# A change to a kernel

A Trainium2 kernel in raw Bass. Each change is traced through the code before it is run; then its result is given, and at the end why.

## The inputs

The reference program's inputs, by name, type and shape:

~~~text
L0_attn_x: float32 [8, 512, 512]
L0_attn_w_attn: float32 [512, 1536]
L0_attn_b_attn: float32 [1536]
L0_attn_w_proj: float32 [512, 512]
L0_attn_b_proj: float32 [512]
L0_ffn_w_fc: float32 [2048, 512]
L0_ffn_w_proj: float32 [512, 2048]
~~~

## The kernel

This version passes the check below. Parts that the changes do not touch are left out, as marked.

~~~python
import numpy as np
from contextlib import ExitStack
import concourse.bass as bass
from concourse import mybir
BATCHES, T, E, HEADS = 8, 512, 512, 16
HD = E // HEADS
F = 4 * E
PARTS = 128
TB = T // PARTS
EC = E // PARTS
FC = F // PARTS
VW = 2 * HD + 1
# ... lines 13 to 30 left out
PAIRS = FC // 2
# ... lines 32 to 35 left out
PAIR2_AT = {h: PAIRS + h - 4 for h in range(4, 4 + PAIRS)}
# ... lines 37 to 44 left out
def general_plan(prev, here, nxt, setup):
# ... lines 46 to 55 left out
    if here:
        for name, n in (("v", 0), ("oT", 0), ("oT", 1), ("proj", 0), ("oT", 2), ("proj", 1), ("oT", 3),
                        ("proj", 2), ("proj", 3), ("v", 1), ("x2T", 0), ("v", 2), ("x2T", 1), ("v", 3),
                        ("x2T", 2), ("x2T", 3)):
# ... lines 60 to 75 left out
def score_base(j):
    return 0 if isinstance(j, int) and j < 0 else 3 * EARLY + 3 * (2 * HEADS - len(STEP_MAX)) * j
def general_base(j):
    if isinstance(j, int) and j <= 0:
        return 0 if j < 0 else N_FIRST
    if isinstance(j, int) and j == BATCHES:
        return N_FIRST + N_SETUP + N_USUAL * (BATCHES - 2) + N_NO_NEXT
    return N_USUAL * j + (N_FIRST + N_SETUP - N_USUAL)
def general_bank(j, k):
    at = general_base(j) if isinstance(j, int) else N_FIRST + N_SETUP
    return (at + k) % 3
assert N_USUAL % 3 == 0 and len(FIRST_MAX) + PAIRS_BEFORE == EARLY
def need(eng, semaphore, count):
    if not isinstance(count, int) or count > 0:
        eng.wait_ge(semaphore, count)
def build(nc, x, w_attn, b_attn, w_proj, b_proj, w_fc, w_down, rope, out):
# ... lines 92 to 98 left out
    with ExitStack() as ctx:
        def sb(name, shape, dt):
            return ctx.enter_context(nc.sbuf_tensor(name, shape, dt))
        def sem(name):
            return ctx.enter_context(nc.semaphore(name))
        wa = sb("wa", [PARTS, 2, EC, 3 * E], f16)
        wp = sb("wp", [PARTS, 2, EC, E], f16)
        t1T = sb("t1T", [PARTS, EC, F], f16)
        t2T = sb("t2T", [PARTS, FC, E], f16)
        c_sum = sb("c_sum", [PARTS, E], f32)
        qk_bias = sb("qk_bias", [PARTS, 2 * EC], f32)
# ... lines 110 to 112 left out
        ones16 = sb("ones16", [PARTS, PARTS], f16)
        ones32 = sb("ones32", [PARTS, PARTS], f32)
        ident32 = sb("ident32", [PARTS, PARTS], f32)
        ident16 = sb("ident16", [PARTS, PARTS], f16)
        identb = sb("identb", [PARTS, PARTS], bf16)
        mask_b = sb("mask_b", [PARTS, PARTS], bf16)
        mask_rows = sb("mask_rows", [PARTS, T], f32)
        mhalf = sb("mhalf", [PARTS, TB], f32)
        qk = sb("qk", [PARTS, 2, HEADS, T], f16)
        v_sb = sb("v_sb", [PARTS, TB, HEADS, VW], f16)
        qkn = sb("qkn", [PARTS, 2, 4, T], f16)
        hT = sb("hT", [PARTS, 2, FC, T], f16)
        xT = sb("xT", [PARTS, 2, EC, T], f16)
        x2T = sb("x2T", [PARTS, 2, EC, T], f16)
        xo = sb("xo", [PARTS, TB, E], f32)
        xn = sb("xn", [PARTS, 2, E], f32)
        x1 = sb("x1", [PARTS, TB, E], f32)
        probs = sb("probs", [PARTS, 2, 2, 1280], f16)
        acc = sb("acc", [PARTS, T], f32)
        acc_add = sb("acc_add", [PARTS, T], f32)
        oA = sb("oA", [PARTS, TB, HD], f32)
        r_sum = sb("r_sum", [PARTS, TB], f32)
        mx = sb("mx", [PARTS, PARTS], f32)
        m_f = sb("m_f", [HEADS * TB, PARTS], f32)
        m_half = sb("m_half", [HEADS * TB, 2, PARTS], f16)
        bn = sb("bn", [PARTS, 4, TB, 6], f32)
        mv = sb("mv", [PARTS, 4, TB, 2], f32)
        veps = sb("veps", [PARTS, 4, TB], f32)
        negm = sb("negm", [PARTS, 4, TB], f32)
        rstd = sb("rstd", [PARTS, 4, TB], f32)
        shift = sb("shift", [PARTS, 4, TB], f32)
        h_negm = sb("h_negm", [PARTS, TB], f32)
        h_msq = sb("h_msq", [PARTS, TB], f32)
        h_var = sb("h_var", [PARTS, TB], f32)
        e_fin = sb("e_fin", [PARTS, TB], f32)
        spare = sb("spare", [PARTS, 1], f32)
        gs = sb("gs", [PARTS, 2 * EC], f32)
        gt = sb("gt", [PARTS, 2], f32)
        gam = sb("gam", [PARTS, 2], f32)
        theta = sb("theta", [PARTS, 2, 2], f32)
        g_sq = sb("g_sq", [PARTS, 2], f32)
        c_fin = sb("c_fin", [PARTS, 1], f32)
        LX, LP, L1, LF = range(4)
        PIECES = EC
        len_piece = FC * E // PIECES
        stage = hT[:, :, :, :].rearrange("p a c t -> p (a c t)").bitcast(f32)
        wa_in = stage[:, 0:EC * 3 * E].rearrange("p (c n) -> p c n", c=EC)
        y_sb = stage[:, 0:2 * E].rearrange("p (r e) -> p r e", r=2)
        xres = stage[:, 2 * E:6 * E].rearrange("p (b e) -> p b e", b=TB)
        oT = hT[:, 1, 8:12, :].rearrange("p c t -> p (c t)").rearrange(
            "p (r a c t) -> p r a c t", r=2, a=2, c=EC)
        temp = qk[:, :, :, :].rearrange("p a h t -> p (a h t)").bitcast(f32)
        rot1 = temp[:, 0:2048].rearrange("p (r n) -> p r n", r=2)
        rot2 = temp[:, 2048:4096].rearrange("p (r n) -> p r n", r=2)
        b_row, b_r1, b_r2 = (temp[0:1, 4096 + 1024 * i:5120 + 1024 * i] for i in range(3))
        vb_in, pb_in = temp[:, 7168:7680], temp[:, 7680:8192]
        rope_sb = probs[:, 0, :, :].rearrange("p a n -> p (a n)").bitcast(f32)[:, 0:2 * E]
        m_stage = acc[:, 0:PARTS]
        t16 = acc_add[:, :].bitcast(f16).rearrange("p (r e) -> p r e", r=2)
        below = acc[:, :].bitcast(f16).rearrange("p (r e) -> p r e", r=2)
        x2T_junk = x2T[:, 0, :, :].rearrange("p c t -> p (c t)")
        score = [ctx.enter_context(nc.psum_tensor(f"score{i}", [PARTS, 512], f32)) for i in range(3)]
        gen = [ctx.enter_context(nc.psum_tensor(f"gen{i}", [PARTS, 512], f32)) for i in range(3)]
        pv = ctx.enter_context(nc.psum_tensor("pv", [PARTS, 512], f32))
        down = ctx.enter_context(nc.psum_tensor("down", [PARTS, 512], f32))
        SQ_STEPS = 3 * FC
        H_SUM, H_SQ = 264, 268
        x_in, xres_in = sem("x_in"), sem("xres_in")
        wv_in, wp_in, rope_in, rows_in = sem("wv_in"), sem("wp_in"), sem("rope_in"), sem("rows_in")
        wqk_in = [sem(f"wqk_in{c}") for c in range(EC)]
        wfc_in, wdown_in = ([sem(f"{n}{i}") for i in range(PIECES)] for n in ("wfc_in", "wdown_in"))
        stacked = [sem(f"stacked{g}") for g in range(4)]
        shift_rows = sem("shift_rows")
        stored = [sem(f"stored{i}") for i in range(2)]
        consts, rows_zero, ident_copy, k_rows = (
            sem(n) for n in ("consts", "rows_zero", "ident_copy", "k_rows"))
        wv_hi, wp_hi, rot_cross, rot_step, rot_done, wqk_hi = (
            sem(n) for n in ("wv_hi", "wp_hi", "rot_cross", "rot_step", "rot_done", "wqk_hi"))
        w_low, w_ready, bias_step, bias_cols = (sem(n) for n in ("w_low", "w_ready", "bias_step", "bias_cols"))
        tern_half2 = sem("tern_half2")
        g_sums, g_step, g_total, tern_half, tern_ready, sign_full, sign_drained = (
            sem(n) for n in ("g_sums", "g_step", "g_total", "tern_half", "tern_ready", "sign_full", "sign_drained"))
        c_full, c_ready = sem("c_full"), sem("c_ready")
        g_full, g_drained = sem("g_full"), sem("g_drained")
        s_full, s_drained = sem("s_full"), sem("s_drained")
        pv_full, pv_drained = sem("pv_full"), sem("pv_drained")
        down_full, down_drained = sem("down_full"), sem("down_drained")
        hsum_full, hsq_full = sem("hsum_full"), sem("hsq_full")
        xn_ready, xT_hi, v_hi, qk_hi, h_full, exp_full = (
            sem(n) for n in ("xn_ready", "xT_hi", "v_hi", "qk_hi", "h_full", "exp_full"))
        gelu_done = sem("gelu_done")
        oT_hi, y_copied, xb_ready, xn2_ready, x2T_hi, fin_ready = (
            sem(n) for n in ("oT_hi", "y_copied", "xb_ready", "xn2_ready", "x2T_hi", "fin_ready"))
        m_neg, m_hi, o_sums, o_recip, o_ready, x1_ready = (
            sem(n) for n in ("m_neg", "m_hi", "o_sums", "o_recip", "o_ready", "x1_ready"))
        bn_done = [sem(f"bn_done{i}") for i in range(4)]
        mv_done = [sem(f"mv_done{i}") for i in range(4)]
        ln_terms = [sem(f"ln_terms{i}") for i in range(4)]
        h_step, h_terms = sem("h_step"), sem("h_terms")
        ln_pow = [sem(f"ln_pow{i}") for i in range(4)]
        ln_ready = [sem(f"ln_ready{i}") for i in range(4)]
        sq_step, out_ready = sem("sq_step"), sem("out_ready")
        signs = down[:, :].bitcast(f16)
        def block_at(s, tb):
            if s == tb:
                return PARTS * s
            return 512 + (PARTS * (tb - 1) if s == 0 else 384 if s == 2 else 512 + PARTS * (tb - 2))
        SCORE_W = (512, 512, 256)
        usual = (True, True, True, False)
        first = [(-1, False, False, True, False), (0, False, True, True, True), (1, *usual)]
        last = [(BATCHES - 1, True, True, False, False), (BATCHES, True, False, False, False)]
        def run(eng, iteration):
            for j, *what in first:
                iteration(j, *what)
            with eng.Fori(2, BATCHES - 1) as j:
# ... lines 228 to 230 left out
        block = ctx.enter_context(nc.Block())
        @block.sync
        def _(sp):
# ... lines 234 to 237 left out
            for c in range(EC):
# ... lines 239 to 245 left out
            for i in PIECE_ORDER:
# ... lines 247 to 249 left out
                sp.dma_start(stage[:, len_piece * i:len_piece * (i + 1)].rearrange("p (u d) -> p u d", u=per),
# ... lines 251 to 255 left out
            def iteration(j, prev, here, nxt, setup):
                G, g0 = general_plan(prev, here, nxt, setup), general_base(j)
                S, s0 = score_plan(here, nxt), score_base(j)
                if nxt and here:
                    row = TB * (j + 1) if isinstance(j, int) else sp.snap(TB * (j + 1))
                    need(sp, xn_ready, TB * (j + 1))
                    if not setup:
                        sp.wait_ge(g_full, g0 - AFTER_O)
                    sp.dma_start(xo[:, :, :], x_v[:, bass.ds(row, TB), :]).then_inc(x_in, 16)
                def load_down(i):
                    sp.wait_ge(tern_ready, FC // PIECES * (i + 1))
                    sp.dma_start(stage[:, len_piece * i:len_piece * (i + 1)], w_down[PARTS * i:PARTS * (i + 1), :]
                                 ).then_inc(wdown_in[i], 16)
                if setup:
# ... lines 270 to 276 left out
                if setup:
                    load_down(PIECES - 1)
                def store(tb):
                    row = TB * (j - 1) + tb if isinstance(j, int) else sp.snap(TB * (j - 1) + tb)
# ... lines 281 to 295 left out
                for g in range(4):
                    if g == 3 and here:
                        if prev:
                            sp.wait_ge(down_full, TB * j)
                        if setup:
                            sp.wait_ge(tern_ready, 2 * FC)
                        row = TB * j if isinstance(j, int) else sp.snap(TB * j)
# ... lines 303 to 311 left out
        @block.tensor
        def _(pe):
            pe.wait_ge(consts, CONSTS)
            pe.wait_ge(ident_copy, 3)
            def bias_columns():
                pe.wait_ge(bias_step, 4)
                for i in range(2 * EC):
                    mm = nc.tensor.matmul(down[:, i:i + 1], b_r1[:, PARTS * i:PARTS * (i + 1)], ones32[0:1, 0:1],
                                          start=True, stop=True)
                mm.then_inc(bias_cols, 1)
            def gamma_total(m):
                pe.wait_ge(g_step, 5 * m + 1)
                if m:
                    pe.wait_ge(sign_drained, PAIRS)
                nc.tensor.matmul(down[:, m:m + 1], ones32[:, :], gt[:, m:m + 1], start=True, stop=True
                                 ).then_inc(g_total, 1)
            def sign_turn(pair):
                if pair:
                    pe.wait_ge(sign_drained, pair)
                pe.wait_ge(tern_ready, 2 * pair + 2)
                for k in range(2):
                    for c in range(EC):
                        at = E * k + PARTS * c
                        mm = nc.tensor.transpose(signs[:, at:at + PARTS], t16[:, k, PARTS * c:PARTS * (c + 1)],
                                                 ident16[:, :])
                mm.then_inc(sign_full, 1)
            def iteration(j, prev, here, nxt, setup):
                G, g0 = general_plan(prev, here, nxt, setup), general_base(j)
                S, s0 = score_plan(here, nxt), score_base(j)
                def claim(name, n):
                    k = G[name, n]
                    need(pe, g_drained, g0 + k - 2)
                    return gen[general_bank(j, k)]
                def drained(name, n):
                    pe.wait_ge(g_drained, g0 + G[name, n] + 1)
                def claim_score(use, i):
                    need(pe, s_drained, s0 + S[use] + i - 2)
                    return score[i]
                def turn(bank, block, n=EC):
                    for c in range(n):
                        mm = nc.tensor.transpose(bank[:, PARTS * c:PARTS * (c + 1)], block(c), ident32[:, :])
                    return mm
                def products(bank, pairs, start=True, stop=True):
                    for n, (a, b) in enumerate(pairs):
                        mm = nc.tensor.matmul(bank[:, :], a, b, start=(start and n == 0),
                                              stop=(stop and n == len(pairs) - 1))
                    return mm
                def up(u):
                    bank = claim("up", u)
                    cols = slice(PARTS * u, PARTS * (u + 1))
                    products(bank, [(t1T[:, c, cols], x2T[:, HI, c, :]) for c in range(EC)], stop=False)
                    if u == 0:
                        pe.wait_ge(g_drained, g0)
                    products(bank, [(t1T[:, c, cols], x2T[:, LO, c, :]) for c in range(EC)], start=False
                             ).then_inc(g_full, 1)
                def hidden_sums(u):
                    drained("up", u)
                    for half in (HI, LO):
                        for tb in range(TB):
                            first, final = u == 0 and half == HI, u == FC - 1 and half == LO
                            mm = nc.tensor.matmul(pv[:, H_SUM + tb:H_SUM + tb + 1],
                                                  hT[:, half, u, PARTS * tb:PARTS * (tb + 1)], ones16[:, 0:1],
                                                  start=first and tb == 0, stop=final, skip_group_check=True)
                    if u == FC - 1:
                        mm.then_inc(hsum_full, 1)
                def square_sums():
                    pe.wait_ge(sq_step, SQ_STEPS * j if here else SQ_STEPS * (j - 1) + FC - 1)
                    for tb in range(TB):
                        mm = nc.tensor.matmul(pv[:, H_SQ + tb:H_SQ + tb + 1], acc[:, PARTS * tb:PARTS * (tb + 1)],
                                              ones32[:, 0:1], start=True, stop=True)
                    mm.then_inc(hsq_full, 1)
                def ffn_down(tb, part):
                    if part == 0:
                        need(pe, down_drained, TB * (j - 1) + tb)
                    for u in range(4 * part, 4 * part + 4):
                        for half in (HI, LO):
                            mm = nc.tensor.matmul(down[:, :], hT[:, half, u, PARTS * tb:PARTS * (tb + 1)], t2T[:, u, :],
                                                  start=(u == 0 and half == HI), stop=(u == FC - 1 and half == LO))
                    if part == 3:
                        mm.then_inc(down_full, 1)
                def max_pass(u, ahead=0, in_general=False):
                    if u % 4 == 0:
                        pe.wait_ge(stacked[u // 4], 192 * (j + ahead + 1))
                    for i, tbs in enumerate(((3,), (0, 2), (1,))):
                        if in_general:
                            bank = claim("next max", 3 * u + i)
                        else:
                            bank = claim_score(("next max" if ahead else "max", u), i)
                        at = 0
                        for tb in tbs:
                            n = PARTS * (tb + 1)
                            mm = nc.tensor.matmul(bank[:, at:at + n], qk[0:96, 0, u, PARTS * tb:PARTS * (tb + 1)],
                                                  qk[0:96, 1, u, 0:n], start=(at == 0), stop=True,
                                                  skip_group_check=True)
                            at += n
                        mm.then_inc(g_full if in_general else s_full, 1)
                def scores(h):
                    def part(bank, at, s, t0, t1, start):
                        return nc.tensor.matmul(bank[:, at:at + t1 - t0], qk[0:98, 1, h, PARTS * s:PARTS * (s + 1)],
                                                qk[0:98, 0, h, t0:t1], start=start, stop=True, skip_group_check=True)
                    if h == 0:
                        pe.wait_ge(k_rows, 16)
                        pe.wait_ge(shift_rows, 32 * (j + 1))
                    bank = claim_score(("scores", h), 0)
                    nc.tensor.matmul(bank[:, :].rearrange("p (b t) -> p b t", b=TB), identb[:, :],
                                     mask_b[:, :].unsqueeze(1).to_broadcast([PARTS, TB, PARTS]),
                                     start=True, stop=False, skip_group_check=True)
                    for s in range(TB):
                        mm = part(bank, PARTS * s, s, PARTS * s, PARTS * (s + 1), False)
                    mm.then_inc(s_full, 1)
                    bank = claim_score(("scores", h), 1)
                    part(bank, 0, 0, PARTS, T, True)
                    part(bank, 384, 2, 3 * PARTS, T, False).then_inc(s_full, 1)
                    bank = claim_score(("scores", h), 2)
                    part(bank, 0, 1, 2 * PARTS, T, True).then_inc(s_full, 1)
# ... lines 427 to 439 left out
                def x_turn(tb):
                    pe.wait_ge(xn_ready, TB * (j + 1) + tb + 1)
                    bank = claim("xT", tb)
                    turn(bank, lambda c: xn[:, tb % 2, PARTS * c:PARTS * (c + 1)]).then_inc(g_full, 1)
                def values(tb):
# ... lines 445 to 449 left out
                    products(bank, [(xT[:, a, c, rows], wa[:, b, c, cols]) for c in range(EC)
                                    for a, b in ((HI, HI), (HI, LO), (LO, HI))] + [(lift[:, :], v_bias[:, :])]
                             ).then_inc(g_full, 1)
                def queries_keys(g, which):
# ... lines 454 to 457 left out
                    products(bank, [(wa[:, a, c, cols], xT[:, b, c, :]) for c in range(EC)
                                    for a, b in ((HI, HI), (HI, LO), (LO, HI))]).then_inc(g_full, 1)
                def o_turn(tb):
# ... lines 461 to 463 left out
                    turn(bank, lambda c: xo[:, tb, PARTS * c:PARTS * (c + 1)]).then_inc(g_full, 1)
                def project(tb):
                    if setup and tb == 0:
# ... lines 467 to 469 left out
                    products(bank, [(lift[:, :], p_bias[:, :])] + [(oT[:, tb % 2, HI, c, :], wp[:, b, c, :])
                                                                  for c in range(EC) for b in (HI, LO)], stop=False)
                    drained("oT", tb)
                    products(bank, [(oT[:, tb % 2, LO, c, :], wp[:, HI, c, :]) for c in range(EC)], start=False
                             ).then_inc(g_full, 1)
                def x2_turn(tb):
                    pe.wait_ge(xn2_ready, TB * j + tb + 1)
                    bank = claim("x2T", tb)
                    turn(bank, lambda c: xn[:, tb % 2, PARTS * c:PARTS * (c + 1)]).then_inc(g_full, 1)
                for u in range(FC):
# ... lines 480 to 493 left out
                    if setup and u in PAIR_AT:
                        sign_turn(PAIR_AT[u])
# ... lines 496 to 499 left out
                    ffn_down(0, 1)
                    hidden_sums(FC - 2)
                    hidden_sums(FC - 1)
                if here:
                    scores(0)
                if prev:
                    ffn_down(0, 2)
                    ffn_down(0, 3)
                    if not here:
                        square_sums()
                if nxt and not here:
                    pe.wait_ge(w_low, 2)
                    for tb in range(TB):
                        values(tb)
                    pe.wait_ge(w_low, 2 + EC)
                for h in range(HEADS):
                    if nxt and h in QK_AT:
                        queries_keys(*QK_AT[h])
                        if not here and QK_AT[h] == (0, 0):
                            bias_columns()
                        if not here and h in FIRST_MAX:
                            max_pass(FIRST_MAX[h], 1)
                        if not here and QK_AT[h] == (3, 1):
                            gamma_total(0)
                    pieces = DOWN_AT.get(h, ()) if prev else ()
                    if h:
                        for tb, part in pieces:
                            ffn_down(tb, part)
                    if here:
                        if h + 1 < HEADS:
                            scores(h + 1)
                        elif nxt:
# ... lines 532 to 542 stand in the diff
                    for pair in range(PAIRS_BEFORE):
                        max_pass(len(FIRST_MAX) + pair, 1)
                        sign_turn(pair)
                if here:
                    if nxt:
                        max_pass(LATE_MAX, 1)
                    o_turn(0)
                    o_turn(1)
                    project(0)
                    o_turn(2)
                    project(1)
                    o_turn(3)
                    project(2)
                    project(3)
                    if setup:
                        pe.wait_ge(sign_drained, 2 * PAIRS)
                        for u in range(FC):
                            mm = nc.tensor.matmul(down[:, :], ones16[:, :], t2T[:, u, :], start=(u == 0),
                                                  stop=(u == FC - 1))
                        mm.then_inc(c_full, 1)
                    if nxt:
                        values(1)
                    x2_turn(0)
                    if nxt:
                        values(2)
                    x2_turn(1)
                    if nxt:
                        values(3)
                    x2_turn(2)
                    x2_turn(3)
            run(pe, iteration)
        @block.scalar
        def _(act):
# ... lines 576 to 579 left out
            def iteration(j, prev, here, nxt, setup):
                G, g0 = general_plan(prev, here, nxt, setup), general_base(j)
# ... lines 582 to 609 left out
                def queries_keys(g, which):
# ... lines 611 to 615 left out
                    high(qkn[:, g % 2, 1 + which, :], bank[:, :], bias=qk_bias[:, EC * which + g:EC * which + g + 1]
# ... lines 617 to 619 left out
                        act.wait_ge(s_full, s0 + S["scores", h] + i + 1)
                        nc.scalar.activation(probs[:, h % 2, HI, 512 * i:512 * i + n], score[i][:, 0:n], ACT.Exp,
                                             scale=1.0 / S_UP)
                        nc.scalar.activation(score[i][:, 0:n], score[i][:, 0:n], ACT.Exp, scale=1.0 / S_UP
                                             ).then_inc(exp_full, 1)
                def final(tb):
                    act.wait_ge(ln_ready[LF], TB * (j - 1) + tb + 1)
                    nc.scalar.activation(xn[:, tb % 2, :], xn[:, tb % 2, :], ACT.Identity, bias=shift[:, LF, tb:tb + 1],
                                         scale=rstd[:, LF, tb:tb + 1]).then_inc(fin_ready, 1)
                def o_turned(tb):
                    high(oT[:, tb % 2, HI, :, :], blocks(filled("oT", tb))).then_inc(oT_hi, 1)
                def copy_y(tb):
                    bank = filled("proj", tb)
                    need(act, x1_ready, TB * j + tb - 1)
                    nc.scalar.activation(y_sb[:, tb % 2, :], bank[:, :], ACT.Copy).then_inc(y_copied, 1)
                def residual(tb):
                    if tb == 0:
                        act.wait_ge(xres_in, 16 * (j + 1))
                    act.wait_ge(ln_ready[LP], TB * j + tb + 1)
                    nc.scalar.activation(xres[:, tb, :], xres[:, tb, :], ACT.Identity, bias=shift[:, LP, tb:tb + 1]
                                         ).then_inc(xb_ready, 1)
                def normalise2(tb):
                    if tb < 2 and prev:
                        act.wait_ge(stored[tb], 16 * 2 * j)
                    act.wait_ge(ln_ready[L1], TB * j + tb + 1)
                    nc.scalar.activation(xn[:, tb % 2, :], x1[:, tb, :], ACT.Identity, bias=shift[:, L1, tb:tb + 1],
                                         scale=rstd[:, L1, tb:tb + 1]).then_inc(xn2_ready, 1)
                def x2_turned(tb):
                    high(x2T[:, HI, :, PARTS * tb:PARTS * (tb + 1)], blocks(filled("x2T", tb))).then_inc(x2T_hi, 1)
                def magnitudes(m, loaded, i):
                    act.wait_ge(loaded[i], 16)
                    done = PIECES + i if m else PIECE_ORDER.index(i)
                    n = PIECES * m + i
                    if done:
                        act.wait_ge(g_sums, done)
                    nc.scalar.activation(x2T_junk, stage[:, len_piece * i:len_piece * (i + 1)], ACT.Abs,
                                         accum_out=gs[:, n:n + 1]).then_inc(g_sums, 1)
                def sign_turned(pair):
                    act.wait_ge(sign_full, pair + 1)
                    if pair < PAIRS:
                        at = 2 * PARTS * pair
                        dst = t1T[:, :, at:at + 2 * PARTS].rearrange("p c (k t) -> p k c t", k=2)
                        src = signs.rearrange("p (k c t) -> p k c t", k=2, c=EC)
                    else:
                        c, half = divmod(pair - PAIRS, 2)
                        dst = t2T[:, 8 * half:8 * half + 8, PARTS * c:PARTS * (c + 1)]
                        src = signs.rearrange("p (c t) -> p c t", t=PARTS)
                    nc.scalar.activation(dst, src, ACT.Copy).then_inc(sign_drained, 1)
                if prev:
                    act.wait_ge(g_step, 12)
                for u in range(FC):
                    if prev:
                        hidden(u)
                    if setup and u in PAIR_AT:
                        sign_turned(PAIR_AT[u])
                    if setup and u >= FC - PIECES + 1:
                        magnitudes(1, wdown_in, u - (FC - PIECES + 1))
                    if nxt and u == X_NORM_AT:
                        act.wait_ge(ln_ready[LX], j + 2)
                        normalise(0)
                        normalise(1)
                    if nxt and u in X_AT:
                        if X_AT[u] == 0:
                            if not here:
                                act.wait_ge(wv_in, 16)
                                high(wa[:, HI, :, 2 * E:3 * E], wa_in[:, :, 2 * E:3 * E], scale=W_UP
                                     ).then_inc(wv_hi, 1)
                        x_turned(X_AT[u])
                        if X_AT[u] + 2 < TB:
                            normalise(X_AT[u] + 2)
                if here:
                    exponents(0)
                if nxt and not here:
                    for c in range(EC):
# ... lines 694 to 696 left out
                for h in range(HEADS):
# ... lines 698 to 707 left out
                    if setup and h == 0:
                        magnitudes(1, wdown_in, PIECES - 1)
                    if setup and h in PAIR2_AT:
                        sign_turned(PAIR2_AT[h])
                    if prev and h in FINISH_AT:
                        final(FINISH_AT[h])
                if nxt and not here:
                    for pair in range(PAIRS_BEFORE):
                        sign_turned(pair)
# ... lines 717 to 750 left out
        @block.vector
        def _(dve):
# ... lines 753 to 771 left out
            def value_weights():
                dve.wait_ge(wv_hi, 1)
                for c in range(EC):
# ... lines 775 to 788 left out
            def biases():
                dve.wait_ge(bias_step, 3)
                dve.wait_ge(rot_cross, 2 * EC + 2)
                V.tensor_tensor(b_r1, b_r1, b_r2, ALU.add).then_inc(bias_step, 1)
            def bias_ready():
                dve.wait_ge(bias_cols, 1)
                V.tensor_scalar(qk_bias[:, :], down[:, 0:2 * EC], W_UP, None, ALU.mult).then_inc(w_ready, 1)
            def projection_weights():
                dve.wait_ge(wp_hi, 1)
                for c in range(EC):
# ... lines 799 to 801 left out
            def iteration(j, prev, here, nxt, setup):
                G, g0 = general_plan(prev, here, nxt, setup), general_base(j)
                S, s0 = score_plan(here, nxt), score_base(j)
                def bank_of(name, n):
                    return gen[general_bank(j, G[name, n])]
                def blocks(bank, n=PARTS):
                    return bank[:, :].rearrange("p (c t) -> p c t", t=n)
                def magnitude(m):
                    dve.wait_ge(g_sums, PIECES * (m + 1))
                    V.tensor_reduce(gt[:, m:m + 1], gs[:, PIECES * m:PIECES * (m + 1)], AX.X, ALU.add
                                    ).then_inc(g_step, 1)
                def thresholds(m):
                    s0 = 1 + 5 * m
                    dve.wait_ge(g_total, m + 1)
                    V.tensor_scalar(gam[:, m:m + 1], down[:, m:m + 1], 1.0 / (F * E), None, ALU.mult
                                    ).then_inc(g_step, 1)
                    dve.wait_ge(g_step, s0 + 1)
                    V.tensor_scalar(theta[:, m, 0:1], gam[:, m:m + 1], EPS_BIT, 0.5, ALU.add, ALU.mult
                                    ).then_inc(g_step, 1)
                    V.tensor_scalar(theta[:, m, 1:2], gam[:, m:m + 1], EPS_BIT, -0.5, ALU.add, ALU.mult
                                    ).then_inc(g_step, 1)
                    V.tensor_tensor(g_sq[:, m:m + 1], gam[:, m:m + 1], gam[:, m:m + 1], ALU.mult).then_inc(g_step, 1)
                    dve.wait_ge(g_step, s0 + 4)
                    if m == 1:
                        V.reciprocal(g_sq[:, 0:1], g_sq[:, 1:2]).then_inc(g_step, 1)
                        dve.wait_ge(g_step, s0 + 5)
                        V.tensor_scalar(c_fin[:, :], g_sq[:, 0:1], EPS_LN, None, ALU.mult).then_inc(g_step, 1)
                        dve.wait_ge(g_step, s0 + 6)
                def ternary(pair):
                    for k in range(2):
                        m, u = divmod(2 * pair + k, FC)
                        if m == 0 and k == 1:
                            if pair:
                                dve.wait_ge(tern_ready, 2 * pair)
                            V.tensor_scalar(below[:, 1, :], stage[:, E * u:E * (u + 1)], theta[:, 0, 1:2], None,
                                            ALU.is_lt).then_inc(tern_half2, 1)
                            dve.wait_ge(tern_half2, pair + 1)
                        else:
                            dve.wait_ge(tern_half, pair + 1 if m == 0 else 2 * pair + k + 1 - PAIRS)
                        if pair and k == 0:
                            dve.wait_ge(sign_full, pair)
                        V.scalar_tensor_tensor(out=t16[:, k, :], in0=stage[:, E * u:E * (u + 1)],
                                               scalar=theta[:, m, 0:1], in1=below[:, k, :], op0=ALU.is_gt,
                                               op1=ALU.subtract).then_inc(tern_ready, 1)
                def hidden_low(u):
                    dve.wait_ge(h_full, FC * (j - 1) + u + 1)
                    low(hT[:, LO, u, :], bank_of("up", u)[:, :], hT[:, HI, u, :]).then_inc(g_drained, 1)
                def maxima(u, ahead=0, in_general=False):
                    if in_general:
                        dve.wait_ge(g_full, g0 + G["next max", 3 * u + 2] + 1)
                    else:
                        dve.wait_ge(s_full, s0 + S["next max" if ahead else "max", u] + 3)
                    V.tensor_copy(spare[:, :], mhalf[:, 0:1])
                    for i, tbs in enumerate(((3,), (0, 2), (1,))):
                        bank = bank_of("next max", 3 * u + i) if in_general else score[i]
                        at = 0
                        for tb in tbs:
                            n = PARTS * (tb + 1)
                            part = bank[:, at:at + n]
                            op = V.tensor_tensor_reduce(part, part, mask_rows[:, T - n:T], 1.0, -3.0e38, ALU.add,
                                                        ALU.max, mx[:, TB * u + tb:TB * u + tb + 1])
                            at += n
                        op.then_inc(g_drained if in_general else s_drained, 1)
                def halve_maxima():
                    bank = bank_of("shift", 0)
                    dve.wait_ge(g_full, g0 + G["shift", 0] + 1)
                    V.tensor_scalar(m_f[:, :], bank[0:HEADS * TB, 0:PARTS], -1.0 / ROW_UP, P_LIFT * S_UP / ROW_UP,
                                    ALU.mult, ALU.add).then_inc(m_neg, 1)
                    dve.wait_ge(m_neg, j + 1)
                    V.tensor_copy(m_half[:, HI, :], m_f[:, :]).then_inc(m_hi, 1)
                    dve.wait_ge(m_hi, j + 1)
                    low(m_half[:, LO, :], m_f[:, :], m_half[:, HI, :]).then_inc(g_drained, 1)
                def moments(ln, tb):
                    V.tensor_scalar(negm[:, ln, tb:tb + 1], bn[:, ln, tb, 1:2], bn[:, ln, tb, 4:5], -0.5,
                                    ALU.add, ALU.mult)
                    V.bn_aggr(mv[:, ln, tb, :], bn[:, ln, tb, :]).then_inc(mv_done[ln], 1)
                def terms(ln, tbs, *var_ops):
                    V.tensor_scalar(veps[:, ln, tbs], mv[:, ln, tbs, 1], *var_ops).then_inc(ln_terms[ln], 1)
                def x_moments(tb):
                    if tb == 0:
                        dve.wait_ge(x_in, 16 * (j + 2))
                    V.bn_stats(bn[:, LX, tb, :], xo[:, tb, :]).then_inc(bn_done[LX], 1)
                    dve.wait_ge(bn_done[LX], TB * (j + 1) + tb + 1)
                    moments(LX, tb)
                    if tb == TB - 1:
                        dve.wait_ge(mv_done[LX], TB * (j + 2))
                        terms(LX, slice(0, TB), EPS_LN, None, ALU.add)
                def hidden_mean():
# ... lines 890 to 933 left out
                def qk_low(g, which):
                    dve.wait_ge(qk_hi, 8 * (j + 1) + 2 * g + which + 1)
                    V.scalar_tensor_tensor(out=qkn[:, g % 2, 3 * which, :], in0=bank_of("qk", (g, which))[:, :],
                                           scalar=qk_bias[:, EC * which + g:EC * which + g + 1],
# ... lines 938 to 982 left out
                def x2_low(tb):
                    dve.wait_ge(x2T_hi, TB * j + tb + 1)
                    cols = slice(PARTS * tb, PARTS * (tb + 1))
                    low(x2T[:, LO, :, cols], blocks(bank_of("x2T", tb)), x2T[:, HI, :, cols]).then_inc(g_drained, 1)
                for u in range(FC):
                    if setup and u in PAIR_AT:
                        ternary(PAIR_AT[u])
# ... lines 990 to 1013 left out
                if nxt and not here:
                    value_weights()
                    for c in range(EC):
                        dve.wait_ge(rot_step, c + 1)
                        dve.wait_ge(rot_cross, 2 * c + 2)
                        V.tensor_tensor(rot1[:, c % 2, :], rot1[:, c % 2, :], rot2[:, c % 2, :], ALU.add
                                        ).then_inc(rot_done, 1)
                        if c >= 1:
                            rotated_low(c - 1)
                            if c + 1 < EC:
                                rotation(c + 1)
                            v_low(c - 1)
                    rotated_low(EC - 1)
                    biases()
                    v_low(TB - 1)
                    bias_ready()
                for h in range(HEADS):
                    if setup and h == 2:
                        magnitude(1)
                    if nxt and h in QK_AT:
                        if not here and QK_AT[h] == (3, 1):
                            magnitude(0)
                        qk_low(*QK_AT[h])
                    if nxt and not here and h in FIRST_MAX:
                        maxima(FIRST_MAX[h], 1)
                    if nxt and not here and h == 3:
                        projection_weights()
                    if prev and h in FINAL_AT:
                        final(FINAL_AT[h])
                    if prev and here and h == SQUARES_AT:
                        hidden_variance()
                        final_terms(0)
                    if here:
# ... lines 1047 to 1052 stand in the diff
                        final_moments(FINAL_AT[h])
                        final_terms(FINAL_AT[h])
                    if setup and h == 2:
                        thresholds(1)
                    if setup and h + 1 in PAIR2_AT:
                        ternary(PAIR2_AT[h + 1])
                if nxt and not here:
                    thresholds(0)
                    dve.wait_ge(k_rows, 16)
                    for pair in range(PAIRS_BEFORE):
                        ternary(pair)
                        maxima(len(FIRST_MAX) + pair, 1)
                if prev and not here:
                    final(3)
                    final_moments(3)
                    final_terms(3)
                if here:
                    if nxt:
                        v_low(0)
                    o_low(0)
                    o_low(1)
                    if nxt:
                        maxima(LATE_MAX, 1)
                    if prev:
                        final(3)
                        final_moments(3)
                        final_terms(3)
                    y_moments(0)
                    o_low(2)
                    y_moments(1)
                    o_low(3)
                    first_sum(0)
# ... lines 1085 to 1099 left out
                if setup:
                    dve.wait_ge(c_full, 1)
                    V.tensor_copy(c_sum[:, :], down[:, :]).then_inc(c_ready, 1)
            run(dve, iteration)
        @block.gpsimd
        def _(pool):
# ... lines 1106 to 1116 left out
            const(P.memset(mhalf[:, :], -0.5))
# ... lines 1118 to 1136 left out
            def crossed_weights():
                pool.wait_ge(rope_in, 16)
                for c in range(EC):
# ... lines 1140 to 1145 left out
            def iteration(j, prev, here, nxt, setup):
                G, g0 = general_plan(prev, here, nxt, setup), general_base(j)
                S, s0 = score_plan(here, nxt), score_base(j)
                def power(ln, tbs, terms_n, n):
                    pool.wait_ge(ln_terms[ln], terms_n)
                    width = tbs.stop - tbs.start
                    P.tensor_tensor(rstd[:, ln, tbs], veps[:, ln, tbs], mhalf[:, 0:width], ALU.pow
# ... lines 1153 to 1178 left out
                def under(n):
# ... lines 1180 to 1184 left out
                    P.tensor_scalar(below[:, n % 2, :], stage[:, E * u:E * (u + 1)], theta[:, m, 1:2], None,
                                    ALU.is_lt).then_inc(tern_half, 1)
# ... lines 1187 to 1190 left out
                for u in range(FC):
                    if prev:
                        squares(u)
                    if setup and u in PAIR_AT:
                        under(2 * PAIR_AT[u])
                    if nxt and u == (5 if setup else 2):
# ... lines 1197 to 1201 left out
                if setup:
# ... lines 1203 to 1243 left out
~~~

## The check

Each version is built for the chip and then run in the instruction-level simulator with its race detector on. The run must end, and the outputs must be finite and agree with the reference within bounds. A version can fail by a data race, a semaphore race, a deadlock, NaN or inf, wrong values, a read of memory that it has not written, or a refusal by the build. The simulator fills memory that was never written with NaN and refuses most reads of bytes that still belong to an earlier tile. The race detector takes semaphore waits and drains, with what follows from them, as order. Queue order serves between TensorE's matmuls and transposes, except in the row-tile case below; on another engine it does not order a compute instruction's write after an earlier compute instruction's read, whatever the distance. It also counts as data races, when nothing orders them, two engines on one PSUM bank and 32-partition quadrant, reads included; two matmuls from different row tiles of one tiling mode into one bank and quadrant; and two Pool instructions in which different Q7 cores both read or both write the same 16 partitions, the cores being counted from each operand's start partition. A wait on an engine's compute instruction covers its earlier compute instructions. Most reads of SBUF or PSUM bytes last written under another tensor's name are refused, padding included.

## Change 1, to the kernel above

~~~diff
--- before.py
+++ after.py
@@ -532,11 +532,11 @@
                             values(0)
                         if setup and h == 2:
                             gamma_total(1)
-                        if setup and h in PAIR2_AT:
-                            sign_turn(PAIR2_AT[h])
                         if nxt and h in STEP_MAX:
                             max_pass(STEP_MAX[h], 1, in_general=True)
                         weigh(h)
+                        if setup and h in PAIR2_AT:
+                            sign_turn(PAIR2_AT[h])
                     if h == 0 and pieces:
                         ffn_down(*pieces[0])
                 if nxt and not here:
@@ -1047,6 +1047,8 @@
                         if nxt and h in STEP_MAX:
                             maxima(STEP_MAX[h], 1, in_general=True)
                         head_output(h)
+                        if setup and h in PAIR2_AT:
+                            ternary(PAIR2_AT[h])
                         if h + 1 < HEADS:
                             probs_low(h + 1)
                     if prev and h in FINAL_AT:
~~~

### Trace

1. Hunk 1 (tensor queue): in the head loop, `sign_turn(PAIR2_AT[h])` moves from before `max_pass(STEP_MAX[h], 1, in_general=True)` and `weigh(h)` to after `weigh(h)`. It touches `t16`, the `down` bank viewed as `signs`, and the semaphores `tern_ready`, `sign_drained` and `sign_full`. Hunk 2 (vector queue): adds `ternary(PAIR2_AT[h])` between `head_output(h)` and `probs_low(h + 1)`. It touches `t16`, `below`, `stage`, `theta`, `tern_half`, `sign_full` and `tern_ready`.

2. Numbers. F = 2048, so FC = 16 and PAIRS = 8. PAIR2_AT maps h = 4..11 to pairs 8..15. These turns occur only with `setup`, which is iteration 0.

3. Does hunk 2 replace a call or duplicate one? The old lines `if setup and h + 1 in PAIR2_AT:` / `ternary(PAIR2_AT[h + 1])` carry no minus and stay after `thresholds(1)`. They run at h = 3..10 for pairs 8..15. The new call runs at h = 4..11 for the same pairs. The vector queue therefore reads: h=3 ternary(8); h=4 ternary(8), ternary(9); h=5 ternary(9), ternary(10); and so on to h=11 ternary(15). Each second-half pair is made twice.

4. Hunk 1 alone: could the later turn stall anything? At h=4 the tensor queue now does scores(5), any max_pass, weigh(4), then sign_turn(8), which waits `tern_ready` >= 18 and `sign_drained` >= 8. Old ternary(8) at vector h=3 needs `sign_full` >= 8, from pair 7, and nothing from weigh(4). ScalarE drains pair 8 at its own h=4 and needs `sign_full` 9. The next ternary(9) needs `sign_full` 9, which follows weigh(4), and weigh(4) does not depend on ternary(9). No cycle shows in the printed lines. The bodies of `weigh` and `head_output` are left out, so their waits are not claimed.

5. First trip of the duplicate. After the first ternary(8), `tern_ready` goes from 16 to 18, which releases sign_turn(8): `pe.wait_ge(tern_ready, 2 * pair + 2)`. Its eight transposes read `t16[:, k, ...]`. The second ternary(8) takes m, u = divmod(16, 16) = (1, 0) for k=0 and waits `tern_half` >= 2*8+0+1-8 = 9, already met by the first call. It then waits `sign_full` >= 8, the increment of pair 7's turn, also met. It then writes `out=t16[:, k, :]`.

6. Is that write ordered after the transposes of pair 8? Their completion is `sign_full` = 9, and the duplicate waits only for 8. A wait in `head_output(4)` on weigh(4) would not help, since hunk 1 places sign_turn(8) after weigh(4) on the tensor queue. In the other direction, the transposes wait only for 18, which the first call supplies. The read by TensorE and the rewrite by VectorE are unordered in both directions. The rewritten values may be equal, but the accesses still conflict.

7. Middle trip. The duplicate raises `tern_ready` to 20, so sign_turn(9), which wants 20, is already released before the real ternary(9) writes `t16`. With `sign_full` = 9 met, ternary(9) writes `t16` while sign_turn(9) may read it: a second race, with pair 8's data possibly sent to pair 9's place in `t2T`. The count stays two or more ahead from here.

8. Last trip. The count ends at 16 + 32 = 48 instead of 32. The queue that reloads part of `stage` waits `sp.wait_ge(tern_ready, 2 * FC)`, which is 32. That value arrives after eight second-half calls: 8, 8, 9, 9, 10, 10, 11, 11. Later ternaries still read `stage`, under which `xres` lies in floats 1024 to 3071. Pairs 12 and up read from float 512*8 = 4096, but duplicates aside the guard no longer means what it did. The printed `xres` slice ends at 6*E = 3072, so those reads lie outside it; this particular suspicion does not add a sure fault.

9. `below` has the same weakness: the Pool queue fills its halves by `under(n)`, and the duplicate's rereads have only the already passed `tern_half` wait. Pool's own guard is left out, so nothing is rested on it.

10. Would something else fail sooner? All increments of `tern_ready` come from one queue, so no wait is met by rival engines. No duplicate wait is unmeetable: `tern_half` and `sign_full` values were reached by the first calls or follow from the tensor queue. Operands are those of the existing call, so the build has nothing new to refuse. Wrong `t2T` values would come later than the detector's report. The forecast is a data race on `t16` between the second ternary(8) and the transposes of sign_turn(8), present on every schedule because no wait orders them.

Verdict before the run: it fails with a data race (chance of passing: 3 in 100).

### Result

The version failed with a data race.

~~~text
RaceCondition: Single-core race (core 0)
READ(acc) without proper synchronization with prior op WRITE(acc) which is Pool instruction #44, but this READ is only synchronized with Pool instructions through #43.
Prior Instruction I-10567 :  PL TensorScalarPtr wait:S[tern_ready]>=17 out=[dt.float16@acc_set:[[1024, 128], [1, 512]]] in=[dt.float32@hT_set+1024:[[8192, 128], [1, 512]], dt.float32@theta_set+3:[[4, 128], [1, 1]]] op0=AluOpType.is_lt reverse0=False op1=AluOpType.bypass reverse1=False apply_transpose=False is_tensor_scalar_addr=False is_scalar_tensor_tensor=False is_tensor_tensor_scan=False negate_second_output=False  update:S[tern_half]++1
Current Instruction I-8344 : DVE TensorScalarPtr wait:S[sign_full]>=8 out=[dt.float16@acc_add_set:[[1024, 128], [1, 512]]] in=[dt.float32@hT_set:[[8192, 128], [1, 512]], dt.float32@theta_set+2:[[4, 128], [1, 1]], dt.float16@acc_set:[[1024, 128], [1, 512]]] op0=AluOpType.is_gt reverse0=False op1=AluOpType.subtract reverse1=False apply_transpose=False is_tensor_scalar_addr=False is_scalar_tensor_tensor=True is_tensor_tensor_scan=False negate_second_output=False  update:S[tern_ready]++1
~~~

## Trying a fix

Steps 3 and 9 found it: the second `ternary(8)` (`sign_full` >= 8, `hT_set` offset 0) rereads `below` in `acc_set`, while Pool, released at `tern_ready` >= 17, writes it from offset 1024, tile 18. Each pair needs one `ternary`; dropping the old call keeps both moves.

~~~diff
--- before.py
+++ after.py
@@ -1057,6 +1057,4 @@
                     if setup and h == 2:
                         thresholds(1)
-                    if setup and h + 1 in PAIR2_AT:
-                        ternary(PAIR2_AT[h + 1])
                 if nxt and not here:
                     thresholds(0)
~~~

Each of pairs 8 to 15 is then made once, and `tern_ready` ends at 32, so the old guards on `below` and `t16` count correctly again. `weigh(h)` precedes `sign_turn` and `head_output(h)` precedes `ternary`, with no printed cycle. The new risk is that pair 15 now comes at h = 11, while the sync queue waits for 32 before group 3; a maximum pass needing `stacked[3]` by then would deadlock. Left-out tables decide that. Chance of passing: 76 in 100.

The patched version passed the check.

The pass confirms that one `ternary` per pair suffices, and that the xres guard at 32 brings no deadlock in the simulator; the patched version was not run on a chip. The patch cures the fault and keeps both moves. It gives up the slack of the old place, since pair 8 is now made at h = 4 and not at the end of h = 3. No other printed place needs mending.

## Why change 1 failed

The deciding rule is in the message: a read must be synchronised with the earlier write that it follows, and this one was synchronised with Pool only up to the instruction before. The wait for `tern_half` >= 9 does not cover Pool's later increment to 11.

In the kernel before the change each filling of a half of `below` was read once. The increment of `tern_ready` followed that read, so Pool's wait protected it.

A chip would be exposed too (not run): the Trainium skill's overview page, "Trainium Architecture — The Big Picture", calls engines independent processors and unsynced concurrent access a real hazard.

The trace in hindsight. Step 3 decided it by seeing that the old call remains. The buffer reported differs from the one forecast: step 10 expected "a data race on `t16` between the second ternary(8) and the transposes of sign_turn(8)", and the report names `below`. Step 9 had this place but rested nothing on it, because Pool's guard is left out; the message prints that guard. The `t16` race of steps 6 and 7 is likely real but no run shows it, and step 6 leans partly on the left-out `head_output`. The counts hold: 9 for `tern_half`, 48 for the final `tern_ready`. In the patched version the final count is 32. Step 4 found no cycle in the later turn, and the pass agrees: the patched version keeps `sign_turn` after `weigh(h)`.

To carry over. When a diff adds a call to a producer routine, look for the old call still standing. If both run, check every wait on absolute counts in the second run, and every buffer that the first run's increment already handed back to another engine.
